# Edge-MLP graph layer with mean aggregation, residual and layer normalisation

A Trainium2 kernel in raw Bass, and a series of changes to it. Each change is traced through the code, then its result is given.

The kernel handles 200000 edges in 196 steps of 1024, of which 60 are sorted steps that select rows by one-hot matrix products and 136 are gathered steps fed by indirect DMAs from Pool. In each step PE runs three layers and a windowed sum, ACT applies the ReLUs, DVE builds picks and one-hots and adds each window into `sums`, and SP moves indices and rows between DRAM and SBUF. Setup and the first `AHEAD` = 7 steps run before a `Fori` loop over passes; each trip runs the remaining steps. After the loop the sums are multiplied by the fourth weight, averaged, added to the centred input and normalised. All order between engines comes from explicit semaphore waits, and each engine runs its own program in order.

## The inputs

The reference program's inputs, by name, type and shape:

~~~text
x: float32 [12500, 32]
src: int32 [200000]
dst: int32 [200000]
edge_attr_4: float32 [200000, 4]
L0_gnn_W1: float32 [64, 64]
L0_gnn_b1: float32 [64]
L0_gnn_W2: float32 [64, 128]
L0_gnn_b2: float32 [128]
L0_gnn_W3: float32 [128, 64]
L0_gnn_b3: float32 [64]
L0_gnn_W4: float32 [64, 32]
L0_gnn_b4: float32 [32]
~~~

## The kernel

This version passes the check below. Parts that the changes do not touch are left out, as marked.

~~~python
import concourse.bass as bass
from concourse import mybir
from contextlib import ExitStack
import math
F32 = mybir.dt.float32
BF16 = mybir.dt.bfloat16
I32 = mybir.dt.int32
I16 = mybir.dt.int16
ALU = mybir.AluOpType
ACT = mybir.ActivationFunctionType
AX = mybir.AxisListType
N, E = 12500, 200000
D, H1, H2, H3 = 32, 64, 128, 64
O = 32
P = 128
EPS = 1e-5
T = P
UT = 4
UE = UT * T
PT = 2 * UT
PE2 = PT * T
S_N = -(-E // PE2)
WIN = 84
KN = WIN // 2
K3 = 3 * KN
XP = 3 * D
SB = 60
HALVES = 64
GB = S_N - SB
B0 = SB * PE2
LP = GB // 2
LC = 2 * PE2
LT = LC // T
FULL = (E - B0) // T
HALF = E - B0 - FULL * T
GATHERS = FULL + 1
LAST = GATHERS - (GB - 1) * PT
TAILE = E - B0 - (GB - 1) * PE2
GT = GB * PT
SBL = -(-GT // T)
LISTS = 2 * SBL * T + 2 * LC
STEPS = []
AHEAD = 7
HALF_STEP, PARTS_STEP = 1, 4
FIRST_SORTED, LAST_SORTED = AHEAD + 3, S_N - 8
SORTED_AT = [FIRST_SORTED + k * (LAST_SORTED - FIRST_SORTED) // (SB - 1) for k in range(SB)]
for n in range(S_N):
    k = sum(1 for at in SORTED_AT if at < n)
    STEPS.append(k if n in SORTED_AT else SB + n - k)
assert sorted(STEPS) == list(range(S_N)) and STEPS[-1] == S_N - 1
NB = -(-N // P)
SPREAD = 4.5
def edge_of(q, side):
    q = min(q, N)
    at = PE2 * q / N + side * (SPREAD * math.sqrt(PE2 * q * (N - q)) / N + 1)
    return min(max(math.floor(at) if side < 0 else math.ceil(at), 0), PE2)
WINDOWS = [(edge_of(P * a, -1), edge_of(P * a + P, 1)) for a in range(NB)]
CN, VCN = 8, 5
AT = [0]
for c, e in WINDOWS:
    AT.append(AT[-1] + e - c)
CHUNK = [round(NB * 0)]
# ... lines 63 to 65 left out
CW = [AT[CHUNK[n + 1]] - AT[CHUNK[n]] for n in range(CN)]
WC = max(CW)
QE, QN = 8, 5
LO = [min(a for a in range(NB) if WINDOWS[a][0] <= p < WINDOWS[a][1]) for p in range(PE2)]
HI = [max(a for a in range(NB) if WINDOWS[a][0] <= p < WINDOWS[a][1]) for p in range(PE2)]
assert all(WINDOWS[a][0] <= p < WINDOWS[a][1] for p in range(PE2) for a in range(LO[p], HI[p] + 1))
TURNS = NB
NROT = NB * P
LIFT = 1000.0
SHIFT = 14
NPAD = N + WIN
R = 10
RX = 3
PLAIN = 5
PB = 512 // LP
YC = 16
YG = 7
NP = 125
NC = N // NP
CH = 512 // (O + 1)
EDGE = (NC - 6 * CH) // 2
CHUNKS = [(0, EDGE)] + [(EDGE + CH * n, CH) for n in range(6)] + [(NC - EDGE, EDGE)]
LAG = 2
XH = 2
XQ = 4
UP = 2 * UT // 2
BASES = SB + UP * LP
C_ID = 0
C_IOTA = C_ID + P
C_OFF = C_IOTA + KN + WIN
C_PID = C_OFF + 2
C_BLK = C_PID + 1
C_END = C_BLK + NB
def build(nc, x, src, dst, W1, b1, W2, b2, W3, b3, W4, b4, consts, bounds, out):
# ... lines 100 to 102 left out
    with ctx:
        def sb(name, shape, dt):
            return ctx.enter_context(nc.sbuf_tensor(name, shape, dt))
        def sem(name):
            return ctx.enter_context(nc.semaphore(name))
        def part(v, first, shape):
            cols = 1
            for n in shape:
                cols *= n
            names = "abcd"[:len(shape)]
            return v[:, first:first + cols].rearrange(
                f"p ({' '.join(names)}) -> p {' '.join(names)}", **dict(zip(names, shape)))
        x_rows = nc.dram_tensor("x_rows", (2 * NROT, 3, D), BF16, kind="Internal").ap()
        z_rows = nc.dram_tensor("z_rows", (N, H1), F32, kind="Internal").ap()
        y_rows = nc.dram_tensor("y_rows", (NPAD, 3, H1), BF16, kind="Internal").ap()
        x_turned = nc.dram_tensor("x_turned", (NROT, 3, D), BF16, kind="Internal").ap()
        dst_rows = nc.dram_tensor("dst_rows", (SB * PE2 + LP * LC,), I16, kind="Internal").ap()
        src_rows = nc.dram_tensor("src_rows", (SB, AT[NB]), I16, kind="Internal").ap()
# ... lines 121 to 186 left out
        WORK = 6 * UE + UE * 2 + 2 * UE + 2 * PT * (H3 + 1)
# ... lines 188 to 210 left out
        ps = ctx.enter_context(nc.psum_tensor("ps", [P, 8, 512], F32))
        XBANK = (0, 7)
# ... lines 213 to 279 left out
        def is_sorted(s):
            return STEPS[s] < SB
        def sorted_by(s):
            return sum(1 for n in range(s + 1) if is_sorted(n))
        GSTEP = [s for s in range(S_N) if not is_sorted(s)]
        SSTEP = [s for s in range(S_N) if is_sorted(s)]
        def gathers_of(g):
            return PT if g < GB - 1 else LAST
        def gathered_by(g):
            return 16 * sum(gathers_of(t) for t in range(g % R, g + 1, R))
        def base_at(s, h):
            n = STEPS[s]
            g = n - SB
            return n if n < SB else SB + (g % 2 * 2 + h) * LP + g // 2
        def is_plain(s):
            return SB <= STEPS[s] < SB + PLAIN
        def gathered_in(s):
            return s + 1 - sorted_by(s)
        def plain_by(s):
            return sum(1 for n in range(s + 1) if is_plain(n))
        def copies_by(s):
            return plain_by(s) + sorted_by(s)
        def windows_in(s):
            return sum(1 if is_sorted(n) else 2 for n in range(s % RX, s + 1, RX))
        def added_by(s):
            return sum(1 if is_sorted(n) else 2 for n in range(s + 1))
        def width(g):
            return min(YC, NC - g * YC)
        def rows_stored(eng, rows):
            for n in range(2):
                eng.wait_ge(rows[n], 2 * 16 * len(range(n, YG, 2)))
        def layer3_copied(eng, s):
            if s < AHEAD - 2:
                eng.wait_ge(s_h3a, s + 1)
            else:
                eng.wait_ge(s_h3c, s + 3 - AHEAD)
        def even_rows(n):
            return slice(0, n // 16 * 16), slice(n // 16 * 16, n)
        def piece(h):
            return slice(h * NC // XH, (h + 1) * NC // XH)
        def end_of_pass(eng, off):
            eng.sem_inc(s_arrive, 1)
            eng.wait_ge(s_open, off + WIN)
        @block.sync
        def _(sp):
# ... lines 325 to 334 left out
            lastp = dst_i[LP - 1:LP, :]
            sp.dma_start(lastp[:, 0:a], dst[B0 + (LP - 1) * LC:E].unsqueeze(0)).then_inc(s_dst, 16)
            sp.dma_start(lastp[:, a:a + 2 * TAILE].rearrange("p (h e) -> p h e", e=TAILE),
                         dst[E - TAILE:E].unsqueeze(0).unsqueeze(0).to_broadcast([1, 2, TAILE])).then_inc(s_dst, 16)
            sp.dma_start(lastp[:, a + 2 * TAILE:LC], dst[E - HALF:E].unsqueeze(0)).then_inc(s_dst, 16)
            for v, t, full, done in ((dst, s_dst_i, True, s_sdst), (src, s_src_i, False, s_ssrc)):
                halves = v[0:HALVES * PE2].rearrange("(p h e) -> p h e", h=2, e=UE)
                for h in range(2):
                    rows = slice(h * HALVES, (h + 1) * HALVES)
                    sp.dma_start(t[rows, 0:UE], halves[:, h, :]).then_inc(done, 16)
                    if full:
                        sp.dma_start(t[rows, UE:PE2], halves[:, 1 - h, :]).then_inc(done, 16)
            sp.wait_ge(s_wz, 1)
            for h in range(2):
# ... lines 349 to 361 left out
            sp.dma_start(y_rows[N:NPAD, :, :].rearrange("n k f -> n (k f)"), zpad[:, :]).then_inc(s_ypad, 16)
            sp.dma_start(x_rows[N:NROT, :, :].rearrange("n k f -> n (k f)"), zpad[0:NROT - N, 0:XP]).then_inc(s_xst, 16)
            for g in range(YG):
                at, w = slice(g * YC, g * YC + width(g)), width(g)
# ... lines 366 to 378 left out
                if g == 1:
                    sp.wait_ge(s_keys, 1)
                    for n, v in enumerate((bound_lo, bound_hi)):
                        sp.dma_start(v[0:SB, :], bounds[n, :].unsqueeze(0).to_broadcast([SB, PE2])).then_inc(s_bound, 16)
            def load_blocks(rows):
                sp.dma_start(xb, rows.rearrange("(a p) k f -> p a (k f)", p=P)).then_inc(s_xb, 16)
            sp.wait_ge(s_base, 1)
            def load_dst(s):
                u, n = s % RX, STEPS[s]
                if s >= RX:
                    sp.wait_ge(s_pick, s - RX + 1)
                if n == 0:
                    sp.wait_ge(s_sorted_st, 16)
                sp.dma_start(dstb[:, u, :], dst_rows[n * PE2:(n + 1) * PE2].unsqueeze(0).to_broadcast([K3, PE2]))\
                    .then_inc(s_dwin[u], 16)
            def load_rows(s):
                u = s % RX
                if s >= RX:
                    for h in range(2):
                        sp.wait_ge(s_l1[h], s - RX + 1)
                if is_sorted(s):
                    first = sp.value_load(base_i[0:1, base_at(s, 0):base_at(s, 0) + 1], min_val=0, max_val=N)
# ... lines 401 to 407 left out
            def store_windows(c):
                if c < VCN:
                    sp.wait_ge(s_stage_v, c + 1)
                else:
                    sp.wait_ge(s_stage, c - VCN + 1)
                a, b = AT[CHUNK[c]], AT[CHUNK[c + 1]]
                sp.dma_start(src_rows[:, a:b], stage[0:SB, a:b]).then_inc(s_stage_st, 16)
            def load_windows(b, c):
                q = b * CN + c
                if b == 0 and c == 0:
                    sp.wait_ge(s_stage_st, 16 * CN)
                    sp.wait_ge(s_maskc, 1)
                if q >= QE:
                    sp.wait_ge(s_hot, q - QE + 1)
                sp.dma_start(spread[:, q % QE, 0:CW[c]], src_rows[b:b + 1, AT[CHUNK[c]]:AT[CHUNK[c + 1]]]
                             .to_broadcast([P, CW[c]])).then_inc(s_spread[q % QE], 16)
            def load_first():
                for s in range(RX):
                    load_dst(s)
                    load_rows(s)
            def step(s):
                if is_sorted(s) and STEPS[s] + 1 < SB:
                    for c in range(CN - QN):
                        load_windows(STEPS[s] + 1, QN + c)
                if s + RX < S_N:
                    load_dst(s + RX)
                    load_rows(s + RX)
                if s == AHEAD:
                    for c in range(CN):
                        store_windows(c)
                if s == SSTEP[0] - 2:
                    for c in range(CN):
                        load_windows(0, c)
                if s + 1 < S_N and is_sorted(s + 1) and STEPS[s + 1] + 1 < SB:
                    for c in range(QN):
                        load_windows(STEPS[s + 1] + 1, c)
                if s == SSTEP[-1] + 1:
                    sp.wait_ge(s_block, CN * SB)
                    for rows in even_rows(NP):
                        sp.dma_start(x_nat[rows, :], x.rearrange("(p c) f -> p (c f)", p=NP)[rows, :]).then_inc(s_x2, 16)
            sp.wait_ge(s_dst_st, 2 * 16)
            sp.wait_ge(s_ypad, 16)
            rows_stored(sp, s_yst)
            load_first()
            for s in range(AHEAD):
                step(s)
                if s == HALF_STEP:
                    sp.wait_ge(s_half, 1)
                    sp.dma_start(key0[0:SB, 0:UE], key0[HALVES:HALVES + SB, UE:PE2]).then_inc(s_across, 16)
                if s == PARTS_STEP:
                    for h in range(XH):
                        sp.wait_ge(s_lo, h + 1)
                        for rows in even_rows(NP):
                            sp.dma_start(x_rows[0:N, :, :].rearrange("(p c) k f -> p c k f", p=NP)[rows, piece(h), :, :],
                                         x_parts[rows, piece(h), :, :]).then_inc(s_xst, 16)
                if s == PARTS_STEP + 1:
                    sp.wait_ge(s_xst, (2 * XH + 1) * 16)
                    load_blocks(x_rows[0:NROT, :, :])
                if s == AHEAD - 1:
                    sp.wait_ge(s_cast, 1)
                    sp.dma_start(dst_rows[0:B0].rearrange("(p e) -> p e", e=PE2), rel16s[:, :]).then_inc(s_sorted_st, 16)
            sp.wait_ge(s_end, 1)
            end = sp.value_load(passes_end[0:1, 0:1], min_val=1, max_val=2 * TURNS * NPAD)
            with sp.Fori(0, end, WIN) as off:
                for s in range(AHEAD, S_N):
                    step(s)
                sp.wait_ge(s_acc, added_by(S_N - 1))
                sp.wait_ge(s_arrive, 4)
                sp.sem_clear(per_pass)
                sp.sem_inc(s_open, WIN)
# ... lines 478 to 498 left out
        def _(pool):
# ... lines 500 to 504 left out
            def gather(g):
# ... lines 506 to 509 left out
                if g >= R:
                    pool.wait_ge(s_turned, g - R + 1)
                for j in range(gathers_of(g)):
                    pool.indirect_dma_start(out=xj[:, u, j % UT, j // UT, 0:w], out_offset=None, in_=rows,
# ... lines 514 to 532 left out
            def add_x(n):
                c0, w = CHUNKS[n]
                at = slice(c0, c0 + w)
                pool.wait_ge(s_m, n + 1)
                nc.gpsimd.tensor_tensor(zc[:, at, :], zc[:, at, :], xc[:, at, :], ALU.add).then_inc(s_z, 1)
            def normalise(n):
                c0, w = CHUNKS[n]
                at = slice(c0, c0 + w)
                pool.wait_ge(s_rstd, n + 1)
                nc.gpsimd.tensor_tensor(zc[:, at, :], zc[:, at, :], rstd[:, at].unsqueeze(2).to_broadcast([NP, w, O]),
                                        ALU.mult).then_inc(s_y, 1)
# ... lines 544 to 550 left out
        def _(act):
# ... lines 552 to 560 left out
            nc.scalar.activation(xj[:, 0:PLAIN, :, :, D:2 * D].rearrange("p r t h f -> p (r t h) f"),
                                 zero[:, 0:1].unsqueeze(1).to_broadcast([P, PLAIN * PT, D]), ACT.Copy).then_inc(s_pads, 1)
            act.wait_ge(s_src, 3 * 16)
            nc.scalar.activation(src_f, src_i, ACT.Copy).then_inc(s_srcf, 1)
            xv = x_nat.rearrange("p (c f) -> p c f", f=D)
            rv = x_res[0:NP, :, :]
            def of_group(bank_cols, g):
                return p_zy.rearrange("p i (t f) -> p t i f", t=4)[:, 0:width(g) // 4, :, bank_cols]
            def four(v, g):
                return v[:, 0:width(g)].rearrange("p (t i) f -> p t i f", i=4)
            def split_rows(g):
                for i in range(4):
                    act.wait_ge(s_zy4[i], g + 1)
                if g >= 2:
                    act.wait_ge(s_zst[g % 2], 2 * 16 * (g // 2))
                    act.wait_ge(s_yst[g % 2], 2 * 16 * (g // 2))
                nc.scalar.activation(four(z_new[g % 2], g), of_group(slice(0, H1), g), ACT.Copy).then_inc(s_znew, 1)
                nc.scalar.activation(four(y_new[g % 2][:, :, 0, :], g), of_group(slice(H1, 2 * H1), g), ACT.Copy)\
                    .then_inc(s_yhi, 1)
            def split_more(g):
                act.wait_ge(s_yres, g + 1)
                nc.scalar.activation(y_new[g % 2][:, 0:width(g), 1, :], y_res[:, 0:width(g), :], ACT.Copy).then_inc(s_ymid, 1)
            for g in range(YG):
                split_rows(g)
                if g == 0:
                    act.wait_ge(s_rel, 1)
                    nc.scalar.activation(rel16, rel_f, ACT.Copy).then_inc(s_rel16, 1)
                split_more(g)
            act.wait_ge(s_w, 15 * 16)
            act.wait_ge(s_set, 2)
            def window_sources(c):
                for a in range(CHUNK[c], CHUNK[c + 1]):
                    c0, c1 = WINDOWS[a]
                    done = nc.scalar.activation(stage[0:SB, AT[a]:AT[a + 1]], src16[:, c0:c1], ACT.Identity,
                                                bias=blk[0:SB, a:a + 1])
                done.then_inc(s_stage, 1)
            def copy_x(s):
                act.wait_ge(s_unit0, sorted_by(s))
                if s >= 1:
                    act.wait_ge(s_l1[0], s)
                nc.scalar.activation(x16[0:XP, 0, :], ps[0:XP, XBANK[0], :], ACT.Copy).then_inc(s_xc[0], 1)
            def relu1(s):
                v = s % 2
                if not is_sorted(s):
                    act.wait_ge(s_turned, gathered_in(s))
                for h in range(2):
                    act.wait_ge(s_l1[h], s + 1)
                if s >= 2:
                    act.wait_ge(s_l2[0], s - 1)
                    act.wait_ge(s_l2[1], s - 1)
                nc.scalar.activation(h1[:, v, :], p_h1, ACT.Relu, bias=b1s[:, 0:1]).then_inc(s_r1, 1)
            def relu2(s):
                v = s % 2
                for h in range(2):
                    act.wait_ge(s_l2[h], s + 1)
                    if s >= 2:
                        act.wait_ge(s_l3, 2 * (s - 1))
                    nc.scalar.activation(h2[:, v, h, :], p_h2[:, h, :], ACT.Relu, bias=b2s[:, 0:1]).then_inc(s_r2[h], 1)
            def relu3(s):
                v = s % 2
                act.wait_ge(s_l3, 2 * (s + 1))
                if s >= 2:
                    act.wait_ge(s_ht, s - 1)
                nc.scalar.activation(h3[:, v, :], p_h3, ACT.Relu, bias=b3s[:, 0:1]).then_inc(s_r3, 1)
            def copy_layer3(s):
                act.wait_ge(s_ht, s + 1)
                if s >= 2:
                    act.wait_ge(s_agg, s - 1)
                nc.scalar.activation(h3t[:, s % 2, :, :, 0:H3], p_ht.rearrange("p (t h f) -> p t h f", t=UT, h=2), ACT.Copy)\
                    .then_inc(s_h3a, 1)
            def step(s):
                if s >= 1:
                    relu2(s - 1)
                if s < S_N and is_sorted(s):
                    copy_x(s)
                if s < S_N:
                    relu1(s)
                if 2 <= s < AHEAD:
                    copy_layer3(s - 2)
                if s >= 1:
                    relu3(s - 1)
            for s in range(AHEAD):
                step(s)
                if s == 0:
                    act.wait_ge(s_lists, 1)
                    nc.scalar.activation(sums[:, 0:LISTS], zero[0:H3 + 1, 0:1].to_broadcast([H3 + 1, LISTS]),
                                         ACT.Copy).then_inc(s_sum0, 1)
                if s in (0, 1):
                    nc.scalar.activation(x_parts[0:NP, piece(s), 0, :], xv[:, piece(s), :], ACT.Copy).then_inc(s_hi, 1)
                if s in (2, 3):
                    act.wait_ge(s_res, s - 1)
                    nc.scalar.activation(x_parts[0:NP, piece(s - 2), 1, :], rv[:, piece(s - 2), :], ACT.Copy).then_inc(s_mid, 1)
                if s == AHEAD - 1:
                    act.wait_ge(s_rowi, 1)
                    nc.scalar.activation(rel16s[:, :], key1[0:SB, :].bitcast(I32), ACT.Copy).then_inc(s_cast, 1)
                    act.wait_ge(s_srci, 1)
                    nc.scalar.activation(src16[:, :], scr0.bitcast(I32), ACT.Copy).then_inc(s_cast, 1)
            act.wait_ge(s_end, 1)
            end = act.value_load(passes_end[0:1, 0:1], min_val=1, max_val=2 * TURNS * NPAD)
            with act.Fori(0, end, WIN) as off:
                act.wait_ge(s_cast, 2)
                act.wait_ge(s_decoded, 1)
                for c in range(VCN, CN):
# ... lines 664 to 671 left out
            def root(n):
                c0, w = CHUNKS[n]
                act.wait_ge(s_var, n + 1)
                nc.scalar.activation(std[:, c0:c0 + w], var[:, c0:c0 + w], ACT.Sqrt, bias=eps[:, 0:1],
                                     scale=1.0 / O).then_inc(s_std, 1)
            def flatten(n):
                c0, w = CHUNKS[n]
                if n >= len(flat):
                    act.wait_ge(s_fin, n - len(flat) + 1)
                nc.scalar.activation(flat[n % len(flat)][:, 0:w, :],
                                     sums[:, 0:N].rearrange("f (p c) -> f c p", c=NC)[:, c0:c0 + w, :], ACT.Copy)\
                    .then_inc(s_flat, 1)
# ... lines 684 to 696 left out
        def _(pe):
            def turn(v, bank, done):
                for b in range(LT):
                    at = b % PB * LP
                    turned = nc.tensor.transpose(ps[:, bank + b // PB, at:at + LP], v[:, b * T:(b + 1) * T], ident[0:LP, 0:LP])
                    if b % PB == PB - 1 or b == LT - 1:
                        turned.then_inc(done, 1)
# ... lines 704 to 710 left out
            def turn_x(g):
                if g >= 1:
                    pe.wait_ge(s_xtc, g)
                for t in range(width(g) // 4):
                    at = (g * YC + 4 * t) * D
                    turned = nc.tensor.transpose(p_xt[:, t, :], x_nat[:, at:at + 4 * D], ident[0:NP, 0:NP])
                turned.then_inc(s_xt, 1)
            def make_rows(g):
                pe.wait_ge(s_xtc, g + 1)
                if g >= 1:
                    pe.wait_ge(s_znew, g)
                    pe.wait_ge(s_yres, g)
                for t in range(width(g) // 4):
                    for i in range(4):
# ... lines 725 to 727 left out
                        if t == width(g) // 4 - 1:
                            made.then_inc(s_zy4[i], 1)
            pe.wait_ge(s_x, 2 * 16)
            turn_x(0)
# ... lines 732 to 758 left out
            def turn_masked():
                pe.wait_ge(s_masked, 1)
                for j in range(PT):
                    turned = nc.tensor.transpose(p_relt[:, j * SB:(j + 1) * SB], masked[:, j * T:(j + 1) * T], ident[0:SB, 0:SB])
                turned.then_inc(s_maskT, 1)
# ... lines 764 to 775 left out
            def free_x(s):
                if s >= 1 and copies_by(s - 1):
                    pe.wait_ge(s_xc[0], copies_by(s - 1))
                if s >= 1 and sorted_by(s - 1):
                    pe.wait_ge(s_xc[1], sorted_by(s - 1))
# ... lines 781 to 788 left out
            def free_layer1(s):
                if s >= 1:
                    pe.wait_ge(s_r1, s)
# ... lines 792 to 798 left out
            def gathered_x(s):
                free_layer1(s)
                turn_rows(s, p_h1)
                add_dst(s)
            def selected_x(s):
# ... lines 804 to 810 left out
                for c in range(CN):
                    q = b * CN + c
                    pe.wait_ge(s_hot, q + 1)
                    for a in range(CHUNK[c], CHUNK[c + 1]):
                        c0, c1 = WINDOWS[a]
                        at = AT[a] - AT[CHUNK[c]] - c0
                        for h in range(2):
                            lo, hi = max(c0, h * UE), min(c1, (h + 1) * UE)
                            if lo < hi:
# ... lines 820 to 823 left out
                                if h == 0 and a == last0:
                                    chosen.then_inc(s_unit0, 1)
                    chosen.then_inc(s_block, 1)
            def selected_layer1(s):
                free_layer1(s)
                for h in range(2):
                    pe.wait_ge(s_xc[h], copies_by(s) if h == 0 else sorted_by(s))
                for k in range(3):
                    for h in range(2):
# ... lines 833 to 872 left out
            def step(s):
                if s < S_N:
                    if is_sorted(s):
                        selected_x(s)
                    elif is_plain(s):
                        plain_x(s)
                    else:
                        gathered_x(s)
                if 2 <= s <= S_N + 1:
                    turn_layer3(s - 2)
                if s >= 3:
                    sum_window(s - 3)
                if s < S_N and is_sorted(s):
                    selected_layer1(s)
                if 1 <= s <= S_N:
                    layer3(s - 1)
                if s < S_N:
                    layer2(s)
# ... lines 891 to 893 left out
            pe.wait_ge(s_missp, 1)
            nc.tensor.transpose(p_few[:, 0:LP], wide_g[:, :], ident[0:LP, 0:LP])
            nc.tensor.transpose(p_few[:, LP:LP + SB], wide_s[0:SB, :], ident[0:SB, 0:SB])
            nc.tensor.transpose(p_few[:, LP + SB:LP + 2 * SB], miss_s[:, :], ident[0:SB, 0:SB]).then_inc(s_fewT, 1)
            pe.wait_ge(s_turns, 1)
            nc.tensor.matmul(p_turns, ones[:, :], few[0:1, 3:4], start=True, stop=True).then_inc(s_turnsT, 1)
            pe.wait_ge(s_end, 1)
            end = pe.value_load(passes_end[0:1, 0:1], min_val=1, max_val=2 * TURNS * NPAD)
            with pe.Fori(0, end, WIN) as off:
                for s in range(AHEAD, S_N + 3):
                    step(s)
                    if s == AHEAD:
                        turn_masked()
                end_of_pass(pe, off)
                with pe.If(off + WIN < end):
                    for s in range(AHEAD):
                        step(s)
            for n, (c0, w) in enumerate(CHUNKS):
                pe.wait_ge(s_flat, n + 1)
                for c in range(w):
                    made = nc.tensor.matmul(ps[0:NP, n, c * (O + 1):(c + 1) * (O + 1)], flat[n % len(flat)][:, c, :], w4s[:, :],
                                            start=True, stop=True)
                made.then_inc(s_fin, 1)
        @block.vector
        def _(dve):
            chain = [0]
            def link(ins):
                chain[0] += 1
                ins.then_inc(s_vc, 1)
                dve.wait_ge(s_vc, chain[0])
# ... lines 924 to 928 left out
            def copy_sources():
                for k in range(3):
                    a, b = k * 4 * T, min((k + 1) * 4 * T, GT)
                    dve.wait_ge(s_srcT, k + 1)
                    nc.vector.tensor_copy(src_t[:, a:b], ps[:, k, 0:b - a]).then_inc(s_idx, 1)
            def subtract_bases():
                dve.wait_ge(s_dst, 5 * 16)
                nc.vector.tensor_reduce(base_p[:, :], dst_i.rearrange("p (h e) -> p h e", h=UP), AX.X, ALU.min)\
                    .then_inc(s_basep, 1)
                dve.wait_ge(s_basep, 1)
                nc.vector.tensor_tensor(rel_f.rearrange("p (h e) -> p h e", h=UP), dst_i.rearrange("p (h e) -> p h e", h=UP),
                                        base_p[:, :].unsqueeze(2).to_broadcast([LP, UP, UE]), ALU.subtract).then_inc(s_rel, 1)
            def widest_gathered():
                dve.wait_ge(s_rel, 1)
                nc.vector.tensor_reduce(wide_g[:, :], rel_f, AX.X, ALU.max).then_inc(s_widep, 1)
            def bases_of_sorted():
                dve.wait_ge(s_sdst, 4 * 16)
                nc.vector.tensor_reduce(base_s[:, :], s_dst_i, AX.X, ALU.min).then_inc(s_basep, 1)
                dve.wait_ge(s_basep, 2)
                nc.vector.tensor_reduce(most_s[:, :], s_dst_i, AX.X, ALU.max).then_inc(s_vc, 1)
                chain[0] += 1
            xv = x_nat.rearrange("p (c f) -> p c f", f=D)
            rv = x_res[0:NP, :, :]
            def layer1_weights():
                dve.wait_ge(s_w1, 8 * 16)
                nc.vector.tensor_tensor(w1zy[:, H1:2 * H1], w1zy[:, H1:2 * H1], w1zy[:, 0:H1], ALU.subtract).then_inc(s_w1s, 1)
            def copy_turned(g):
                dve.wait_ge(s_xt, g + 1)
                if g >= 2:
                    for i in range(4):
                        dve.wait_ge(s_zy4[i], g - 1)
                nc.vector.tensor_copy(x_t[:, g % 2, 0:width(g) // 4, :], p_xt[:, 0:width(g) // 4, :]).then_inc(s_xtc, 1)
            def split_rows(g):
                dve.wait_ge(s_yhi, g + 1)
                if g >= 1:
                    dve.wait_ge(s_ymid, g)
                    dve.wait_ge(s_ylo, g)
                cols = p_zy.rearrange("p i (t f) -> p t i f", t=4)[:, 0:width(g) // 4, :, H1:2 * H1]
                nc.vector.tensor_tensor(y_res[:, 0:width(g), :].rearrange("p (t i) f -> p t i f", i=4), cols,
                                        y_new[g % 2][:, 0:width(g), 0, :].rearrange("p (t i) f -> p t i f", i=4),
                                        ALU.subtract).then_inc(s_yres, 1)
            def split_last(g):
                dve.wait_ge(s_ymid, g + 1)
                nc.vector.tensor_tensor(y_new[g % 2][:, 0:width(g), 2, :], y_res[:, 0:width(g), :],
                                        y_new[g % 2][:, 0:width(g), 1, :], ALU.subtract).then_inc(s_ylo, 1)
            def copy_bases():
                dve.wait_ge(s_baseT, 1)
# ... lines 976 to 985 left out
            def weights():
# ... lines 987 to 993 left out
                link(nc.vector.tensor_scalar(w4mean[:, :], w4mean[:, :], -1.0 / O, None, ALU.mult))
                nc.vector.tensor_scalar(w4s[:, 0:O], w4s[:, 0:O], w4mean[:, 0:1], None, ALU.add).then_inc(s_ready, 1)
            def subtract_part0(h):
                dve.wait_ge(s_hi, h + 1)
                nc.vector.tensor_tensor(rv[:, piece(h), :], xv[:, piece(h), :], x_parts[0:NP, piece(h), 0, :],
                                        ALU.subtract).then_inc(s_res, 1)
            def subtract_part1(h):
                dve.wait_ge(s_mid, h + 1)
                nc.vector.tensor_tensor(x_parts[0:NP, piece(h), 2, :], rv[:, piece(h), :], x_parts[0:NP, piece(h), 1, :],
                                        ALU.subtract).then_inc(s_lo, 1)
            def decode():
                key, rel_i, src_i32 = key0[0:SB, :].bitcast(I32), key1[0:SB, :].bitcast(I32), scr0.bitcast(I32)
                block, lo, hi = scr1, bound_lo[0:SB, :], bound_hi[0:SB, :]
                dve.wait_ge(s_lo, XH)
                nc.vector.tensor_scalar(rel_i, key, (1 << SHIFT) - 1, None, ALU.bitwise_and).then_inc(s_rowi, 1)
                nc.vector.tensor_scalar(src_i32, key, SHIFT, (1 << SHIFT) - 1, ALU.logical_shift_right, ALU.bitwise_and)\
                    .then_inc(s_srci, 1)
# ... lines 1011 to 1068 left out
            def keys_of(n):
                halves = [key0[:, 0:UE], key0[:, UE:PE2]]
                whole = [key0[0:SB, :], key1[0:SB, :]]
                if n < across:
                    return halves[n % 2], halves[(n + 1) % 2]
                return whole[(n - across) % 2], whole[(n - across + 1) % 2]
            def merge(n):
# ... lines 1076 to 1084 left out
                if n == across - 1:
                    last.then_inc(s_half, 1)
                else:
                    link(last)
            BESIDE = [(0, 0)] + [(5 * g, 5 * g + 5) for g in range(YG - 2)] + [(5 * (YG - 2), 5 * (YG - 2) + 8)]
            FIRST = [(BESIDE[-1][1], 39), (39, across), (across, across + 2), (across + 2, across + 6),
                     (across + 6, len(merges))]
            assert across % 2 == 1 and (len(merges) - across) % 2 == 0
            copy_sources()
            layer1_weights()
            copy_turned(0)
            subtract_bases()
            copy_turned(1)
            for g in range(YG):
                split_rows(g)
                if 0 < g < YG - 1:
                    copy_turned(g + 1)
                if g == 0:
                    bases_of_sorted()
                if g == 2:
                    copy_bases()
                if g == 3:
                    dve.wait_ge(s_cst, 16)
                    place_windows(link)
                    nc.vector.tensor_copy(base_i[:, :], base_f[:, :]).then_inc(s_base, 1)
                if g == 4:
# ... lines 1111 to 1127 left out
            def link_pass(ins):
                linked[0] += 1
                ins.then_inc(s_centre, 1)
                dve.wait_ge(s_centre, linked[0])
            def mask_sorted():
                link_pass(nc.vector.tensor_scalar(scr_m, turn16[:, :], turn_r[0:SB, :], None, ALU.is_equal))
                nc.vector.scalar_tensor_tensor(masked, rel16s[:, :], LIFT, scr_m, ALU.add, ALU.mult).then_inc(s_masked, 1)
            def window_sources(c):
                for a in range(CHUNK[c], CHUNK[c + 1]):
                    c0, c1 = WINDOWS[a]
                    last = nc.vector.tensor_scalar(stage[0:SB, AT[a]:AT[a + 1]], src16[:, c0:c1], blk[0:SB, a:a + 1], None,
                                                   ALU.add)
                last.then_inc(s_stage_v, 1)
            def copy_masked():
                dve.wait_ge(s_maskT, 1)
                nc.vector.tensor_copy(dst_rel[:, 0:SB * PT].rearrange("e (b j) -> e j b", j=PT),
                                      p_relt.rearrange("e (j b) -> e j b", j=PT)).then_inc(s_maskc, 1)
            def build_pick(s):
                u, v = s % RX, s % 2
                dve.wait_ge(s_dwin[u], 16 * (s // RX + 1))
                if s >= 2:
                    for h in range(2):
                        dve.wait_ge(s_l1[h], s - 1)
                if is_sorted(s):
                    nc.vector.tensor_scalar(pick[:, v, 0, :], dstb[:, u, :], node_off[0:K3, 1:2], None, ALU.is_equal)
                    last = nc.vector.tensor_scalar(pick[:, v, 1, :], dstb[:, u, :], node_off[0:K3, 2:3], None, ALU.is_equal)
                else:
                    last = nc.vector.tensor_scalar(pick[:, v, 0, :], dstb[:, u, :], node_off[0:K3, 0:1], None, ALU.is_equal)
                last.then_inc(s_pick, 1)
            def build_hot(b, c):
                q = b * CN + c
                dve.wait_ge(s_spread[q % QE], 16 * (q // QE + 1))
                if q >= QN:
                    dve.wait_ge(s_block, q - QN + 1)
                nc.vector.tensor_scalar(hot[:, q % QN, 0:CW[c]], spread[:, q % QE, 0:CW[c]], cst[:, C_PID:C_PID + 1], None,
                                        ALU.is_equal).then_inc(s_hot, 1)
            def copy_x(s):
                if s >= 1:
                    for h in range(2):
                        dve.wait_ge(s_l1[h], s)
                if is_sorted(s):
                    dve.wait_ge(s_block, CN * sorted_by(s))
                    nc.vector.tensor_copy(x16[0:XP, 1, :], ps[0:XP, XBANK[1], :]).then_inc(s_xc[1], 1)
                else:
                    dve.wait_ge(s_turned, gathered_in(s))
                    nc.vector.tensor_copy(xcat[:, 0, :], p_x).then_inc(s_xc[0], 1)
            def copy_layer3(s):
                dve.wait_ge(s_ht, s + 1)
                if s >= 2:
                    dve.wait_ge(s_agg, s - 1)
                nc.vector.tensor_copy(h3t[:, s % 2, :, :, 0:H3], p_ht.rearrange("p (t h f) -> p t h f", t=UT, h=2))\
                    .then_inc(s_h3c, 1)
            def build_onehot(s):
                v, n = s % 2, STEPS[s]
                if s >= 2:
                    dve.wait_ge(s_agg, s - 1)
                if n == 0:
                    dve.wait_ge(s_maskc, 1)
                if s == 0:
                    dve.wait_ge(s_dst_st, 2 * 16)
                nodes, w = (iota_s, WIN) if n < SB else (iota_g, KN)
                for j in range(PT):
                    last = nc.vector.tensor_scalar(onehot[:, v, j, 0:w], nodes[:, :], dst_rel[:, n * PT + j:n * PT + j + 1],
                                                   None, ALU.is_equal)
                last.then_inc(s_oh, 1)
            def add_sums(s):
                dve.wait_ge(s_agg, s + 1)
                w = WIN if is_sorted(s) else KN
                for h in range(1 if is_sorted(s) else 2):
                    if s == 0 and h == 0:
                        dve.wait_ge(s_sum0, 1)
                        dve.wait_ge(s_sum1, 1)
                    else:
                        dve.wait_ge(s_acc, added_by(s - 1) + h if s else h)
                    first = dve.value_load(base_i[0:1, base_at(s, h):base_at(s, h) + 1], min_val=0, max_val=N)
                    win = sums[:, bass.ds(first, w)]
                    nc.vector.tensor_tensor(win, win, p_agg[:, h * KN:h * KN + w], ALU.add).then_inc(s_acc, 1)
            def centre_x(q):
                cs = slice(q * NC // XQ, (q + 1) * NC // XQ)
                link_pass(nc.vector.tensor_reduce(xmean[:, cs], xc[:, cs, :], AX.X, ALU.add))
                link_pass(nc.vector.tensor_scalar(xmean[:, cs], xmean[:, cs], 1.0 / D, None, ALU.mult))
                link_pass(nc.vector.tensor_tensor(xc[:, cs, :], xc[:, cs, :],
                                                  xmean[:, cs].unsqueeze(2).to_broadcast([NP, NC // XQ, D]), ALU.subtract))
            def step(s):
                if s < S_N and is_sorted(s):
                    for c in range(QN, CN):
                        build_hot(STEPS[s], c)
                if s < S_N and (is_sorted(s) or is_plain(s)):
                    copy_x(s)
                if AHEAD <= s <= S_N + 1:
                    copy_layer3(s - 2)
                if s + 1 < S_N:
                    build_pick(s + 1)
                if 2 <= s <= S_N + 1:
                    build_onehot(s - 2)
                if s >= 3:
                    add_sums(s - 3)
                for lead, some in ((2, (0, 1)), (1, (2, 3, 4))):
                    if s + lead < S_N and is_sorted(s + lead):
                        for c in some:
                            build_hot(STEPS[s + lead], c)
# ... lines 1229 to 1240 left out
            count_passes()
            dve.wait_ge(s_end, 1)
            end = dve.value_load(passes_end[0:1, 0:1], min_val=1, max_val=2 * TURNS * NPAD)
            with dve.Fori(0, end, WIN) as off:
                dve.wait_ge(s_cast, 2)
                dve.wait_ge(s_decoded, 1)
                mask_sorted()
                for c in range(VCN):
                    window_sources(c)
                for s in range(AHEAD, S_N + 3):
                    step(s)
                    if s == AHEAD:
                        copy_masked()
                    if SSTEP[-1] + 3 <= s < SSTEP[-1] + 3 + XQ:
                        if s == SSTEP[-1] + 3:
                            dve.wait_ge(s_x2, 2 * 16)
                        centre_x(s - SSTEP[-1] - 3)
                dve.wait_ge(s_acc, added_by(S_N - 1))
                end_of_pass(dve, off)
                dve.sem_inc(s_begun, 1)
                with dve.If(off + WIN < end):
                    moves = [0]
                    def moved(ins):
                        moves[0] += 1
                        ins.then_inc(s_moved, 1)
                        dve.wait_ge(s_moved, moves[0])
# ... lines 1267 to 1278 left out
            def variance(n):
                c0, w = CHUNKS[n]
                dve.wait_ge(s_sq, n + 1)
                nc.vector.tensor_reduce(var[:, c0:c0 + w], zq[:, c0:c0 + w, :], AX.X, ALU.add).then_inc(s_var, 1)
            def inverse(n):
                c0, w = CHUNKS[n]
                dve.wait_ge(s_std, n + 1)
                nc.vector.reciprocal(rstd[:, c0:c0 + w], std[:, c0:c0 + w]).then_inc(s_rstd, 1)
            for n in range(len(CHUNKS) + LAG + 1):
                if n > LAG:
                    variance(n - LAG - 1)
                if n < len(CHUNKS):
# ... lines 1291 to 1296 left out
                    nc.vector.tensor_tensor(zc[:, cs, :], prod[:, :, 0:O],
                                            rcnt[:, cs].unsqueeze(2).to_broadcast([NP, w, O]), ALU.mult).then_inc(s_m, 1)
                if n > LAG:
                    inverse(n - LAG - 1)
_INS = ['x', 'src', 'dst', 'L0_gnn_W1', 'L0_gnn_b1', 'L0_gnn_W2', 'L0_gnn_b2', 'L0_gnn_W3', 'L0_gnn_b3', 'L0_gnn_W4',
        'L0_gnn_b4']
def kernel(**inputs):
# ... lines 1304 to 1309 left out
    for name in _INS:
        a = _np.ascontiguousarray(inputs[name])
        arrays[f"in_{name}"] = a
        args.append(nc.dram_tensor(f"in_{name}", a.shape, _mybir.dt.from_np(a.dtype), kind="ExternalInput").ap())
# ... lines 1314 to 1321 left out
    for name, v in (("in_consts", c), ("in_bounds", _np.array([LO, HI], _np.float32))):
        arrays[name] = v
        args.append(nc.dram_tensor(name, v.shape, _mybir.dt.from_np(v.dtype), kind="ExternalInput").ap())
    args.append(nc.dram_tensor("out_0", (N, O), F32, kind="ExternalOutput").ap())
# ... lines 1326 to 1329 left out
~~~

## The check

Each version is built for the chip and then run in the instruction-level simulator with its race detector on. The run must end, and the outputs must be finite and agree with the reference within bounds. A version can fail by a data race (a PSUM bank conflict among them), a semaphore race, a deadlock, NaN or inf, wrong values, a read of memory that it has not written, or a refusal by the build. The simulator fills memory that was never written with NaN and refuses most reads of bytes that still belong to an earlier tile.

## Change 1, to the kernel above

~~~diff
--- before.py
+++ after.py
@@ -42,7 +42,7 @@
 STEPS = []
 AHEAD = 7
 HALF_STEP, PARTS_STEP = 1, 4
-FIRST_SORTED, LAST_SORTED = AHEAD + 3, S_N - 8
+FIRST_SORTED, LAST_SORTED = AHEAD + 2, S_N - 8
 SORTED_AT = [FIRST_SORTED + k * (LAST_SORTED - FIRST_SORTED) // (SB - 1) for k in range(SB)]
 for n in range(S_N):
     k = sum(1 for at in SORTED_AT if at < n)
@@ -450,6 +450,9 @@
             rows_stored(sp, s_yst)
             load_first()
             for s in range(AHEAD):
+                if s == AHEAD - 1:
+                    sp.wait_ge(s_cast, 1)
+                    sp.dma_start(dst_rows[0:B0].rearrange("(p e) -> p e", e=PE2), rel16s[:, :]).then_inc(s_sorted_st, 16)
                 step(s)
                 if s == HALF_STEP:
                     sp.wait_ge(s_half, 1)
@@ -463,9 +466,6 @@
                 if s == PARTS_STEP + 1:
                     sp.wait_ge(s_xst, (2 * XH + 1) * 16)
                     load_blocks(x_rows[0:NROT, :, :])
-                if s == AHEAD - 1:
-                    sp.wait_ge(s_cast, 1)
-                    sp.dma_start(dst_rows[0:B0].rearrange("(p e) -> p e", e=PE2), rel16s[:, :]).then_inc(s_sorted_st, 16)
             sp.wait_ge(s_end, 1)
             end = sp.value_load(passes_end[0:1, 0:1], min_val=1, max_val=2 * TURNS * NPAD)
             with sp.Fori(0, end, WIN) as off:
@@ -580,7 +580,16 @@
             def split_more(g):
                 act.wait_ge(s_yres, g + 1)
                 nc.scalar.activation(y_new[g % 2][:, 0:width(g), 1, :], y_res[:, 0:width(g), :], ACT.Copy).then_inc(s_ymid, 1)
+            def copy_turned(g):
+                act.wait_ge(s_xt, g + 1)
+                if g >= 2:
+                    for i in range(4):
+                        act.wait_ge(s_zy4[i], g - 1)
+                nc.scalar.activation(x_t[:, g % 2, 0:width(g) // 4, :], p_xt[:, 0:width(g) // 4, :], ACT.Copy).then_inc(s_xtc, 1)
+            copy_turned(0)
             for g in range(YG):
+                if g + 1 < YG:
+                    copy_turned(g + 1)
                 split_rows(g)
                 if g == 0:
                     act.wait_ge(s_rel, 1)
@@ -599,6 +608,12 @@
                 if s >= 1:
                     act.wait_ge(s_l1[0], s)
                 nc.scalar.activation(x16[0:XP, 0, :], ps[0:XP, XBANK[0], :], ACT.Copy).then_inc(s_xc[0], 1)
+            def copy_plain(s):
+                act.wait_ge(s_turned, gathered_in(s))
+                if s >= 1:
+                    for h in range(2):
+                        act.wait_ge(s_l1[h], s)
+                nc.scalar.activation(xcat[:, 0, :], p_x, ACT.Copy).then_inc(s_xc[0], 1)
             def relu1(s):
                 v = s % 2
                 if not is_sorted(s):
@@ -952,12 +967,6 @@
             def layer1_weights():
                 dve.wait_ge(s_w1, 8 * 16)
                 nc.vector.tensor_tensor(w1zy[:, H1:2 * H1], w1zy[:, H1:2 * H1], w1zy[:, 0:H1], ALU.subtract).then_inc(s_w1s, 1)
-            def copy_turned(g):
-                dve.wait_ge(s_xt, g + 1)
-                if g >= 2:
-                    for i in range(4):
-                        dve.wait_ge(s_zy4[i], g - 1)
-                nc.vector.tensor_copy(x_t[:, g % 2, 0:width(g) // 4, :], p_xt[:, 0:width(g) // 4, :]).then_inc(s_xtc, 1)
             def split_rows(g):
                 dve.wait_ge(s_yhi, g + 1)
                 if g >= 1:
@@ -1092,13 +1101,9 @@
             assert across % 2 == 1 and (len(merges) - across) % 2 == 0
             copy_sources()
             layer1_weights()
-            copy_turned(0)
             subtract_bases()
-            copy_turned(1)
             for g in range(YG):
                 split_rows(g)
-                if 0 < g < YG - 1:
-                    copy_turned(g + 1)
                 if g == 0:
                     bases_of_sorted()
                 if g == 2:
@@ -1165,12 +1170,8 @@
                 if s >= 1:
                     for h in range(2):
                         dve.wait_ge(s_l1[h], s)
-                if is_sorted(s):
-                    dve.wait_ge(s_block, CN * sorted_by(s))
-                    nc.vector.tensor_copy(x16[0:XP, 1, :], ps[0:XP, XBANK[1], :]).then_inc(s_xc[1], 1)
-                else:
-                    dve.wait_ge(s_turned, gathered_in(s))
-                    nc.vector.tensor_copy(xcat[:, 0, :], p_x).then_inc(s_xc[0], 1)
+                dve.wait_ge(s_block, CN * sorted_by(s))
+                nc.vector.tensor_copy(x16[0:XP, 1, :], ps[0:XP, XBANK[1], :]).then_inc(s_xc[1], 1)
             def copy_layer3(s):
                 dve.wait_ge(s_ht, s + 1)
                 if s >= 2:
@@ -1186,9 +1187,14 @@
                 if s == 0:
                     dve.wait_ge(s_dst_st, 2 * 16)
                 nodes, w = (iota_s, WIN) if n < SB else (iota_g, KN)
-                for j in range(PT):
-                    last = nc.vector.tensor_scalar(onehot[:, v, j, 0:w], nodes[:, :], dst_rel[:, n * PT + j:n * PT + j + 1],
-                                                   None, ALU.is_equal)
+                if s < AHEAD:
+                    last = nc.vector.tensor_tensor(onehot[:, v, :, 0:w], nodes[:, :].unsqueeze(1).to_broadcast([P, PT, w]),
+                                                   dst_rel[:, n * PT:(n + 1) * PT].unsqueeze(2).to_broadcast([P, PT, w]),
+                                                   ALU.is_equal)
+                else:
+                    for j in range(PT):
+                        last = nc.vector.tensor_scalar(onehot[:, v, j, 0:w], nodes[:, :],
+                                                       dst_rel[:, n * PT + j:n * PT + j + 1], None, ALU.is_equal)
                 last.then_inc(s_oh, 1)
             def add_sums(s):
                 dve.wait_ge(s_agg, s + 1)
@@ -1212,7 +1218,7 @@
                 if s < S_N and is_sorted(s):
                     for c in range(QN, CN):
                         build_hot(STEPS[s], c)
-                if s < S_N and (is_sorted(s) or is_plain(s)):
+                if s < S_N and is_sorted(s):
                     copy_x(s)
                 if AHEAD <= s <= S_N + 1:
                     copy_layer3(s - 2)
@@ -1247,10 +1253,9 @@
                 mask_sorted()
                 for c in range(VCN):
                     window_sources(c)
+                copy_masked()
                 for s in range(AHEAD, S_N + 3):
                     step(s)
-                    if s == AHEAD:
-                        copy_masked()
                     if SSTEP[-1] + 3 <= s < SSTEP[-1] + 3 + XQ:
                         if s == SSTEP[-1] + 3:
                             dve.wait_ge(s_x2, 2 * 16)
~~~

The change starts sorted steps one earlier, stores `rel16s` sooner, moves `copy_turned` to ACT, defines `copy_plain` there, drops DVE's plain copy, batches early one-hots and moves `copy_masked` ahead of DVE's loop steps. Two things are to be checked: whether DVE's `s_maskT` wait is met with `turn_masked` after PE's `step(AHEAD)`, and whether every plain step fills `xcat` and raises `s_xc[0]` to `copies_by(s)`.

PE's loop runs `step(7)` and then `turn_masked`; DVE now waits for `s_maskT` before its own `step(7)`. PE's `step(7)` sums window 4, whose one-hot DVE builds in prefix `step(6)`, and pick 7 is built there too. The two placements form no circle by those needs, and neither engine gets as far as the loop.

Steps 0 to 4 are plain, with `copies_by` 1 to 5. DVE now calls `copy_x` only under `is_sorted(s)`. `copy_plain` is defined on ACT, but ACT's `step` calls `relu2`, `copy_x`, `relu1`, `copy_layer3` and `relu3`, not `copy_plain`. The increment of `s_xc[0]` that remains is ACT's `copy_x`, first at step 9.

So `xcat[:, 0, :]` is not filled and `s_xc[0]` stays 0, while `copies_by(0)` is 1. PE stops there, with layer 1 of step 0, which multiplies `xcat` in lines left out, not done. `relu1(0)` on ACT waits for `s_l1[0]` at 1, which that layer raises. `copy_x(9)` stands nine steps behind `relu1(0)` on ACT. DVE stops in `build_pick(2)` on `s_l1` too. PE and ACT wait for each other: a deadlock.

Verdict: it deadlocks.

Result: the version deadlocked.

~~~text
DeadlockException: Deadlock detected!
simulate(): machine quiescent with 9 timeline(s) still parked — deadlock:
  Core 0: PE waits for ACT, ACT waits for PE.
  The program has branches, so an instruction said to be still to come may never run.
  Core 0: PE is stuck at I-14278 (Matmult, kernel.py:812): x_copied_unit0 (Sem226) is 0 and must be >= 1. ACT I-10991 (Activation, kernel.py:610) would add 1, but comes 133 instructions after I-10788, where ACT is stuck; 59 more instructions would add to it.
  Core 0: ACT is stuck at I-10788 (EventSemaphore, just before kernel.py:626): layer1_unit0 (Sem214) is 0 and must be >= 1. PE I-14281 (Matmult, kernel.py:787) would add 1, but comes 2 instructions after I-14278, where PE is stuck; 202 more instructions would add to it.
[cut]
~~~

## Change 2, to the kernel above

This one passes the check and is taken as given; some later changes start from it.

~~~diff
--- before.py
+++ after.py
@@ -42,7 +42,7 @@
 STEPS = []
 AHEAD = 7
 HALF_STEP, PARTS_STEP = 1, 4
-FIRST_SORTED, LAST_SORTED = AHEAD + 3, S_N - 8
+FIRST_SORTED, LAST_SORTED = AHEAD + 2, S_N - 8
 SORTED_AT = [FIRST_SORTED + k * (LAST_SORTED - FIRST_SORTED) // (SB - 1) for k in range(SB)]
 for n in range(S_N):
     k = sum(1 for at in SORTED_AT if at < n)
@@ -450,6 +450,9 @@
             rows_stored(sp, s_yst)
             load_first()
             for s in range(AHEAD):
+                if s == AHEAD - 1:
+                    sp.wait_ge(s_cast, 1)
+                    sp.dma_start(dst_rows[0:B0].rearrange("(p e) -> p e", e=PE2), rel16s[:, :]).then_inc(s_sorted_st, 16)
                 step(s)
                 if s == HALF_STEP:
                     sp.wait_ge(s_half, 1)
@@ -463,9 +466,6 @@
                 if s == PARTS_STEP + 1:
                     sp.wait_ge(s_xst, (2 * XH + 1) * 16)
                     load_blocks(x_rows[0:NROT, :, :])
-                if s == AHEAD - 1:
-                    sp.wait_ge(s_cast, 1)
-                    sp.dma_start(dst_rows[0:B0].rearrange("(p e) -> p e", e=PE2), rel16s[:, :]).then_inc(s_sorted_st, 16)
             sp.wait_ge(s_end, 1)
             end = sp.value_load(passes_end[0:1, 0:1], min_val=1, max_val=2 * TURNS * NPAD)
             with sp.Fori(0, end, WIN) as off:
@@ -580,7 +580,16 @@
             def split_more(g):
                 act.wait_ge(s_yres, g + 1)
                 nc.scalar.activation(y_new[g % 2][:, 0:width(g), 1, :], y_res[:, 0:width(g), :], ACT.Copy).then_inc(s_ymid, 1)
+            def copy_turned(g):
+                act.wait_ge(s_xt, g + 1)
+                if g >= 2:
+                    for i in range(4):
+                        act.wait_ge(s_zy4[i], g - 1)
+                nc.scalar.activation(x_t[:, g % 2, 0:width(g) // 4, :], p_xt[:, 0:width(g) // 4, :], ACT.Copy).then_inc(s_xtc, 1)
+            copy_turned(0)
             for g in range(YG):
+                if g + 1 < YG:
+                    copy_turned(g + 1)
                 split_rows(g)
                 if g == 0:
                     act.wait_ge(s_rel, 1)
@@ -599,6 +608,12 @@
                 if s >= 1:
                     act.wait_ge(s_l1[0], s)
                 nc.scalar.activation(x16[0:XP, 0, :], ps[0:XP, XBANK[0], :], ACT.Copy).then_inc(s_xc[0], 1)
+            def copy_plain(s):
+                act.wait_ge(s_turned, gathered_in(s))
+                if s >= 1:
+                    for h in range(2):
+                        act.wait_ge(s_l1[h], s)
+                nc.scalar.activation(xcat[:, 0, :], p_x, ACT.Copy).then_inc(s_xc[0], 1)
             def relu1(s):
                 v = s % 2
                 if not is_sorted(s):
@@ -629,6 +644,8 @@
                 nc.scalar.activation(h3t[:, s % 2, :, :, 0:H3], p_ht.rearrange("p (t h f) -> p t h f", t=UT, h=2), ACT.Copy)\
                     .then_inc(s_h3a, 1)
             def step(s):
+                if s < S_N and is_plain(s):
+                    copy_plain(s)
                 if s >= 1:
                     relu2(s - 1)
                 if s < S_N and is_sorted(s):
@@ -900,10 +917,9 @@
             pe.wait_ge(s_end, 1)
             end = pe.value_load(passes_end[0:1, 0:1], min_val=1, max_val=2 * TURNS * NPAD)
             with pe.Fori(0, end, WIN) as off:
+                turn_masked()
                 for s in range(AHEAD, S_N + 3):
                     step(s)
-                    if s == AHEAD:
-                        turn_masked()
                 end_of_pass(pe, off)
                 with pe.If(off + WIN < end):
                     for s in range(AHEAD):
@@ -952,12 +968,6 @@
             def layer1_weights():
                 dve.wait_ge(s_w1, 8 * 16)
                 nc.vector.tensor_tensor(w1zy[:, H1:2 * H1], w1zy[:, H1:2 * H1], w1zy[:, 0:H1], ALU.subtract).then_inc(s_w1s, 1)
-            def copy_turned(g):
-                dve.wait_ge(s_xt, g + 1)
-                if g >= 2:
-                    for i in range(4):
-                        dve.wait_ge(s_zy4[i], g - 1)
-                nc.vector.tensor_copy(x_t[:, g % 2, 0:width(g) // 4, :], p_xt[:, 0:width(g) // 4, :]).then_inc(s_xtc, 1)
             def split_rows(g):
                 dve.wait_ge(s_yhi, g + 1)
                 if g >= 1:
@@ -1092,13 +1102,9 @@
             assert across % 2 == 1 and (len(merges) - across) % 2 == 0
             copy_sources()
             layer1_weights()
-            copy_turned(0)
             subtract_bases()
-            copy_turned(1)
             for g in range(YG):
                 split_rows(g)
-                if 0 < g < YG - 1:
-                    copy_turned(g + 1)
                 if g == 0:
                     bases_of_sorted()
                 if g == 2:
@@ -1165,12 +1171,8 @@
                 if s >= 1:
                     for h in range(2):
                         dve.wait_ge(s_l1[h], s)
-                if is_sorted(s):
-                    dve.wait_ge(s_block, CN * sorted_by(s))
-                    nc.vector.tensor_copy(x16[0:XP, 1, :], ps[0:XP, XBANK[1], :]).then_inc(s_xc[1], 1)
-                else:
-                    dve.wait_ge(s_turned, gathered_in(s))
-                    nc.vector.tensor_copy(xcat[:, 0, :], p_x).then_inc(s_xc[0], 1)
+                dve.wait_ge(s_block, CN * sorted_by(s))
+                nc.vector.tensor_copy(x16[0:XP, 1, :], ps[0:XP, XBANK[1], :]).then_inc(s_xc[1], 1)
             def copy_layer3(s):
                 dve.wait_ge(s_ht, s + 1)
                 if s >= 2:
@@ -1212,7 +1214,7 @@
                 if s < S_N and is_sorted(s):
                     for c in range(QN, CN):
                         build_hot(STEPS[s], c)
-                if s < S_N and (is_sorted(s) or is_plain(s)):
+                if s < S_N and is_sorted(s):
                     copy_x(s)
                 if AHEAD <= s <= S_N + 1:
                     copy_layer3(s - 2)
@@ -1247,10 +1249,9 @@
                 mask_sorted()
                 for c in range(VCN):
                     window_sources(c)
+                copy_masked()
                 for s in range(AHEAD, S_N + 3):
                     step(s)
-                    if s == AHEAD:
-                        copy_masked()
                     if SSTEP[-1] + 3 <= s < SSTEP[-1] + 3 + XQ:
                         if s == SSTEP[-1] + 3:
                             dve.wait_ge(s_x2, 2 * 16)
~~~

## Change 3, on top of change 2

~~~diff
--- before.py
+++ after.py
@@ -450,9 +450,6 @@
             rows_stored(sp, s_yst)
             load_first()
             for s in range(AHEAD):
-                if s == AHEAD - 1:
-                    sp.wait_ge(s_cast, 1)
-                    sp.dma_start(dst_rows[0:B0].rearrange("(p e) -> p e", e=PE2), rel16s[:, :]).then_inc(s_sorted_st, 16)
                 step(s)
                 if s == HALF_STEP:
                     sp.wait_ge(s_half, 1)
@@ -466,6 +463,9 @@
                 if s == PARTS_STEP + 1:
                     sp.wait_ge(s_xst, (2 * XH + 1) * 16)
                     load_blocks(x_rows[0:NROT, :, :])
+                if s == AHEAD - 1:
+                    sp.wait_ge(s_cast, 1)
+                    sp.dma_start(dst_rows[0:B0].rearrange("(p e) -> p e", e=PE2), rel16s[:, :]).then_inc(s_sorted_st, 16)
             sp.wait_ge(s_end, 1)
             end = sp.value_load(passes_end[0:1, 0:1], min_val=1, max_val=2 * TURNS * NPAD)
             with sp.Fori(0, end, WIN) as off:
@@ -1188,9 +1188,14 @@
                 if s == 0:
                     dve.wait_ge(s_dst_st, 2 * 16)
                 nodes, w = (iota_s, WIN) if n < SB else (iota_g, KN)
-                for j in range(PT):
-                    last = nc.vector.tensor_scalar(onehot[:, v, j, 0:w], nodes[:, :], dst_rel[:, n * PT + j:n * PT + j + 1],
-                                                   None, ALU.is_equal)
+                if s < AHEAD:
+                    last = nc.vector.tensor_tensor(onehot[:, v, :, 0:w], nodes[:, :].unsqueeze(1).to_broadcast([P, PT, w]),
+                                                   dst_rel[:, n * PT:(n + 1) * PT].unsqueeze(2).to_broadcast([P, PT, w]),
+                                                   ALU.is_equal)
+                else:
+                    for j in range(PT):
+                        last = nc.vector.tensor_scalar(onehot[:, v, j, 0:w], nodes[:, :],
+                                                       dst_rel[:, n * PT + j:n * PT + j + 1], None, ALU.is_equal)
                 last.then_inc(s_oh, 1)
             def add_sums(s):
                 dve.wait_ge(s_agg, s + 1)
~~~

The change moves SP's store of `rel16s` back after `step(AHEAD - 1)` and builds the one-hots of steps below `AHEAD` with one broadcast `tensor_tensor`. Two things are to be checked: whether the broadcast compare writes the same `onehot` values as the per-column loop, and whether the store that raises `s_sorted_st` is issued before SP reaches the `load_dst` that waits on it.

For `s < AHEAD` the step is gathered: `n` is `60 + s`, `nodes` is `iota_g` and `w` is 42. The broadcast compare puts `iota_g[p, k] == dst_rel[p, n * 8 + j]` into `onehot[p, v, j, k]`, for 8 values of `j` and 42 of `k`. The loop's eight `tensor_scalar` calls compare the same pairs, so the values hold.

The version it starts from has `FIRST_SORTED` = 9, so `STEPS[9]` is 0. SP's prefix `step(6)` calls `load_dst(9)`, which passes `s_pick` at 7, finds `n == 0` and waits for 16 on `s_sorted_st`. The `dma_start` that adds 16 now stands after `step(6)` in SP's own program. SP waits at 0 for an increment that lies behind its wait.

SP never enters its loop, so `load_windows(0, c)` is not issued and `s_spread[0]` stays 0. DVE's `step(7)` stops in `build_hot(0, 0)`, leaving `s_hot` at 0. PE's step 9 waits for `s_hot` at 1 and cannot raise `s_unit0`, for which ACT's `copy_x(9)` waits. All stand still in a deadlock.

Verdict: it deadlocks.

Result: the version deadlocked.

~~~text
DeadlockException: Deadlock detected!
simulate(): machine quiescent with 42 timeline(s) still parked — deadlock:
  core 0 I-11008: parked on SemWait { wait: SyncWait { sync_type: semaphore, id: 211, ant_name: Some("unit0_selected"), wait_mode: sem_ge_imm, wait_value: Some(1), wait_reg: None }, receive_overhead_ns: 4 }
  core 0 I-14634: parked on DeviceAcquire { device: Engine { engine: PE, component: WAIT_STAGE }, role: OTHER, parts: DeviceParts { mask: 65535, mode: 0 } }
  core 0 I-14634: parked on SemWait { wait: SyncWait { sync_type: semaphore, id: 209, ant_name: Some("source_onehots"), wait_mode: sem_ge_imm, wait_value: Some(1), wait_reg: None }, receive_overhead_ns: 29 }
  core 0 I-14635: parked on DeviceAcquire { device: Engine { engine: PE, component: WAIT_STAGE }, role: OTHER, parts: DeviceParts { mask: 65535, mode: 0 } }
[cut]
~~~

## Change 4, on top of change 2

~~~diff
--- before.py
+++ after.py
@@ -1188,9 +1188,14 @@
                 if s == 0:
                     dve.wait_ge(s_dst_st, 2 * 16)
                 nodes, w = (iota_s, WIN) if n < SB else (iota_g, KN)
-                for j in range(PT):
-                    last = nc.vector.tensor_scalar(onehot[:, v, j, 0:w], nodes[:, :], dst_rel[:, n * PT + j:n * PT + j + 1],
-                                                   None, ALU.is_equal)
+                if s < AHEAD:
+                    last = nc.vector.tensor_tensor(onehot[:, v, :, 0:w], nodes[:, :].unsqueeze(1).to_broadcast([P, PT, w]),
+                                                   dst_rel[:, n * PT:(n + 1) * PT].unsqueeze(2).to_broadcast([P, PT, w]),
+                                                   ALU.is_equal)
+                else:
+                    for j in range(PT):
+                        last = nc.vector.tensor_scalar(onehot[:, v, j, 0:w], nodes[:, :],
+                                                       dst_rel[:, n * PT + j:n * PT + j + 1], None, ALU.is_equal)
                 last.then_inc(s_oh, 1)
             def add_sums(s):
                 dve.wait_ge(s_agg, s + 1)
~~~

The change builds the one-hots of steps below `AHEAD` with one broadcast `tensor_tensor` per step instead of `PT` `tensor_scalar` calls, keeping the loop for later steps. Two things are to be checked: whether the broadcast views of `nodes` and `dst_rel` pair each element of `onehot` as the loop does, and whether the single `s_oh` increment covers all columns that `sum_window` reads.

The first sorted step is 9, so steps 0 to 6 have `n` = 60 to 66, `nodes` = `iota_g` and `w` = 42. In the loop, call `j` compares `iota_g[p, k]` with the scalar `dst_rel[p, n * 8 + j]`. In the broadcast form `nodes[:, :].unsqueeze(1)` repeats over the 8 columns, and `dst_rel[:, n * PT:(n + 1) * PT].unsqueeze(2)` repeats over the 42 nodes. Element `[p, j, k]` meets the same pair and gets the same 0 or 1. Both inputs span all 128 partitions and start in one quadrant, as the Trainium skill, "VectorE: DVE Perf Modes", asks of two SBUF inputs. Columns 480 to 535 lie outside the 0 to 479 that `copy_masked` writes.

One instruction now writes all 8 × 42 = 336 elements of slot `s % 2` in each partition, and `last` names it. Its increment of `s_oh` comes at completion, one per step, so a count of `s + 1` covers every column of step `s`. The wait for `s_agg` at `s - 1` stands ahead of it, so the slot's reader of step `s - 2` is finished. `s < AHEAD` is fixed at build time, so steps 5 and 6, built in the loop, pair likewise.

Verdict: it passes the check.

Result: the version passed the check.

## Change 5, on top of change 4

~~~diff
--- before.py
+++ after.py
@@ -42,7 +42,7 @@
 STEPS = []
 AHEAD = 7
 HALF_STEP, PARTS_STEP = 1, 4
-FIRST_SORTED, LAST_SORTED = AHEAD + 2, S_N - 8
+FIRST_SORTED, LAST_SORTED = AHEAD + 3, S_N - 8
 SORTED_AT = [FIRST_SORTED + k * (LAST_SORTED - FIRST_SORTED) // (SB - 1) for k in range(SB)]
 for n in range(S_N):
     k = sum(1 for at in SORTED_AT if at < n)
~~~

The change sets `FIRST_SORTED` from `AHEAD + 2` to `AHEAD + 3`, which shifts the sorted steps and what `STEPS` and `SSTEP` derive from them. Two things are to be checked: whether `load_windows(0, c)` at `SSTEP[0] - 2` still precedes the `build_hot` calls waiting on `s_spread`, and whether the early `rel16s` store and `copy_masked` remain ordered before the readers of `dst_rows` and `dst_rel`.

`SORTED_AT[0]` becomes 10, so SP issues `load_windows(0, c)` in `step(8)`. The `build_hot` calls move with it: `s + 2 == 10` puts chunks 0 and 1 at the end of DVE's `step(8)`, chunks 2 to 4 in `step(9)` and 5 to 7 in `step(10)`. Ahead of those loads SP needs `s_pick` at 9, from `build_pick(8)` in DVE's `step(7)`, and `s_l1` at 9, from PE's step 8, which is gathered and takes no one-hot of sources. `s_stage_st` at 128 comes from the stores of SP's `step(7)`, and `s_maskc` precedes DVE's `step(7)`. SP reaches the loads while DVE waits on `s_spread[0]`, so the wait ends.

`STEPS[9]` is now 69, and `load_dst(9)` reads from element 70656, beyond the 61440 that the store writes. `load_dst(10)`, with `n == 0`, is issued in SP's loop `step(7)`. The store stands ahead of prefix `step(6)`, and the wait for its 16 guards the read. `copy_masked` fills `dst_rel` columns 0 to 479 before DVE's `step(7)`; their first reader, `build_onehot(10)` in `step(12)`, also waits for `s_maskc`.

Verdict: it passes the check.

Result: the version passed the check.
